# A change to a kernel

A Trainium2 kernel in raw Bass. Each change is traced through the code before it is run; then its result is given, and at the end why.

## The inputs

From the reference program:

~~~python
kernel_name = 'mk_adaln_ffn_d1_seqx_r2_4e7306'
~~~

The reference program's inputs, by name, type and shape:

~~~text
x: float32 [16, 512, 1024]
cond_1024: float32 [16, 512]
L0_cond_W3: float32 [512, 1024]
L0_cond_b3: float32 [1024]
L0_cond_W2: float32 [1024, 1024]
L0_cond_b2: float32 [1024]
L0_ffn_W_base: float32 [1024, 1024]
L0_ffn_b_base: float32 [1024]
L0_ffn_A_s: float32 [1024, 16]
L0_ffn_B_s: float32 [16, 1024]
L0_ffn_A_r: float32 [6, 1024, 16]
L0_ffn_B_r: float32 [6, 16, 1024]
L0_ffn_W_router: float32 [1024, 6]
L0_ffn_b_router: float32 [6]
~~~

## The kernel

This version passes the check below. Parts that the changes do not touch are left out, as marked.

~~~python
from contextlib import ExitStack
import concourse.bass as bass
from concourse import mybir
F32 = mybir.dt.float32
F32R = mybir.dt.float32r
ALU = mybir.AluOpType
ACT = mybir.ActivationFunctionType
AX = mybir.AxisListType
P = 128
NPROD = 7
H = 4
G11, G22, G12, G21 = range(4)
ONTO = (2, 3, 4, 6)
BATCH_OF = {G11: 0, G21: 0, G12: 1, G22: 1}
HALF_OF = {G11: 0, G21: 1, G12: 0, G22: 1}
C11, C12, C22, C21 = range(4)
GB, GA = range(2)
Q11, Q12, Q21, Q22 = range(4)
def adaln_ffn(nc, xT, condT, w3, w2, b2, wbase, bbase, acat, bcat, brouter, outT, E, R):
    NB, K, _, T = xT.shape
    NP = NB // 2
    D = K * P
    QK = w3.shape[1]
    AC = P
    assert E + (E + 1) * R <= AC
    TT = T // P
    HALF = K // 2
    OPS = NPROD * H
    LAST = NP - 1
    ALL = 2 * NP
    y_dram = nc.dram_tensor("y_scratch", (NB, K, P, T), F32, kind="Internal").ap()
    hw_dram = nc.dram_tensor("hw_scratch", (NB, AC, T), F32, kind="Internal").ap()
    logits_dram = nc.dram_tensor("logits_scratch", (NB, E, T), F32, kind="Internal").ap()
    gates_dram = nc.dram_tensor("gates_scratch", (NB, E, T), F32, kind="Internal").ap()
    with ExitStack() as ctx:
        def sb(name, shape, dt=F32, stack=ctx):
            return stack.enter_context(nc.sbuf_tensor(name, shape, dt))
        def sem(name):
            return ctx.enter_context(nc.semaphore(name))
        act_hi = sb("act_hi", [P, 2 * H, T], F32R)
        act_lo = sb("act_lo", [P, 2 * H, T], F32R)
        src = sb("src", [P, 4 * H, T])
# ... lines 43 to 47 left out
        buf1 = sb("buf1", [P, H, T])
# ... lines 49 to 52 left out
        w3_raw = sb("w3_raw", [P, 2, QK, D // 2], F32, early)
        r11 = sb("r11", [P, H, T], F32, early)
        r12 = sb("r12", [P, H, T], F32, early)
        sb("early_pad1", [P, 3 * H, T], F32, early)
        zeros = sb("zeros", [P, T], mybir.dt.bfloat16, early)
        cond_b3 = sb("cond_b3", [P, QK * NB + K], F32, early)
        cond_sb = cond_b3[:, 0:QK * NB].rearrange("p (k b) -> p k b", b=NB)
# ... lines 60 to 84 left out
        b2_sb = sb("b2_sb", [P, K], F32, stage1)
        qn = sb("qn", [P, K, NB], F32, stage1)
        vsum = sb("vsum", [P, 4 * H], F32, stage1)
        shift = sb("shift", [P, 4 * H], F32, stage1)
        shift2 = sb("shift2", [P, H], F32, stage1)
        sb("pad8", [P, T - K - K * NB - 9 * H], F32, stage1)
# ... lines 91 to 97 left out
        rank = sb("rank", [P, TT, E], F32, stage1)
        lmax = sb("lmax", [P, TT], F32, stage1)
        den = sb("den", [P, TT], F32, stage1)
        bb_sb = sb("bb_sb", [P, K], F32, stage1)
# ... lines 102 to 119 left out
        ps = ctx.enter_context(nc.psum_tensor("ps", [P, 8, T], F32))
        Z_BANK = 4
        H_BANK = {GA: 6, GB: 7}
        WARM_BANK = HALF
        q_banks = [ps[:, h * HALF:(h + 1) * HALF, 0:NB] for h in range(2)]
        warm_set = sem("warm_set")
        cond_loaded = sem("cond_loaded")
        bias_loaded = sem("bias_loaded")
        w3_loaded = [sem(f"w3_loaded{n}") for n in range(2 * QK)]
        w2_loaded = [sem(f"w2_loaded{n}") for n in range(3 * H)]
        q_sum = sem("q_sum")
        q_biased = sem("q_biased")
        q_ready = sem("q_ready")
        first_hi_done = sem("first_hi_done")
        w2_hi_done = sem("w2_hi_done")
        s4_hi_done = sem("s4_hi_done")
        s3_hi_done = sem("s3_hi_done")
        a22_hi_done = sem("a22_hi_done")
        w2_lo_done = sem("w2_lo_done")
        s2_hi_done = sem("s2_hi_done")
        s1_hi_done = sem("s1_hi_done")
        s1_made = sem("s1_made")
        s2_made = sem("s2_made")
        s4_made = sem("s4_made")
        s3_made = sem("s3_made")
        const_step = sem("const_step")
        grow_set = sem("grow_set")
        x_loaded = [sem(f"x_loaded{t}") for t in range(4 * H)]
        first_x_rest = sem("first_x_rest")
        first_w2_rest = sem("first_w2_rest")
        first_mean = sem("first_mean")
        x_scaled = {q: sem(f"x_scaled{q}") for q in (G11, G22, G21)}
        shift_made = [sem(f"shift_made{q}") for q in ("a1", "b2", "t1", "a2")]
        shift2_made = sem("shift2_made")
        t1_made = sem("t1_made")
        t2_made = sem("t2_made")
        t3_made = sem("t3_made")
        t4_made = sem("t4_made")
        hi_done = sem("hi_done")
        lo_done = sem("lo_done")
        op_used = sem("op_used")
        bank_done = sem("bank_done")
        p0_copied = sem("p0_copied")
        u2_copied = sem("u2_copied")
        u4_copied = sem("u4_copied")
        c11_done = sem("c11_done")
        relu_done = sem("relu_done")
        c12_done = sem("c12_done")
        c22_done = sem("c22_done")
        c21_done = sem("c21_done")
# ... lines 170 to 205 left out
        lr_lo_done = sem("lr_lo_done")
        lr_done = sem("lr_done")
        c11_low = sem("c11_low")
        c11_out = sem("c11_out")
        x12_loaded = [sem(f"x12_loaded{j}") for j in range(H)]
        x22_added = sem("x22_added")
        x21_added = sem("x21_added")
        last_half_stored = sem("last_half_stored")
        def slot(g, n, k):
            return H * ((g + n) % 2) + k
        def op_no(g, n, k):
            return OPS * g + H * n + k + 1
        def used_no(g, n, k):
            return (H - 1) * (NPROD * g + n) + k + 1
        def group_no(g, n, j):
            return OPS * g + H * n + j + 1
        def four(g, j):
            return H * g + j + 1
        def scaled_no(i, k):
            return H * i + k + 1
        def y_no(i, c, j):
            return 4 * H * i + H * c + j + 1
        def gate_no(i, w):
            return 2 * i + w + 1
        def loads(g, q, n=0):
            if g < NP:
                return 16 * (g + 1)
            return 16 * (NP + {G11: 1, G21: 1, G12: 3, G22: 2}[q] * (g - NP) + n + 1)
        tile = lambda q, k: H * q + k
        STEPS = 10
        WB_ORDER = (0, 1, 3, 2, 4, 5, 6)
        wb_no = lambda n, k: H * WB_ORDER.index(n) + k + 1
        block = ctx.enter_context(nc.Block())
        @block.sync
        def _(sp):
            def load_x(i, q, k):
                sp.dma_start(src[:, tile(q, k), :], xT[2 * i + BATCH_OF[q], H * HALF_OF[q] + k]
                             ).then_inc(x_loaded[tile(q, k)], 16)
            def load_y(p, q, k):
                if q == G11:
                    sp.wait_ge(buf1_stored[k], 16 * (2 * p + 1))
                elif q == G12:
                    sp.wait_ge(buf1_stored[k], 16 * (2 * p + 2))
                elif q == G22:
                    sp.wait_ge(buf3_stored[k], 16 * (p + 1))
                else:
                    sp.wait_ge(buf2_stored[k], 16 * (p + 1))
                sp.dma_start(src[:, tile(q, k), :], y_dram[2 * p + BATCH_OF[q], H * HALF_OF[q] + k]
                             ).then_inc(x_loaded[tile(q, k)], 16)
            def load_next(i, q, k):
                if i < LAST:
                    load_x(i + 1, q, k)
                else:
                    load_y(0, q, k)
            def load_w3(h, k):
                sp.dma_start(w3_raw[:, h, k], w3[h, k]).then_inc(w3_loaded[h * QK + k], 16)
            def load_w2(q, raw, k):
                sp.dma_start(raw[:, k, :], w2[q // 2, H * (q % 2) + k]).then_inc(w2_loaded[H * min(q, Q21) + k], 16)
            def load_quadrant(out, q, done):
                first = K * (q // 2) + H * (q % 2)
                sp.dma_start(out, wbase[first:first + H].rearrange("k p w -> p k w")).then_inc(done, 16)
            def store_logits(i, w):
                sp.wait_ge(h_copied, gate_no(i, w))
                sp.dma_start(logits_dram[2 * i + (w == GB)], h_sb[w][0:E, :]).then_inc(logits_stored, 16)
            def load_logits(i, w):
                n = gate_no(i, w)
                sp.wait_ge(logits_stored, 16 * n)
                if n > 1:
                    sp.wait_ge(exp_done, n - 1)
                sp.dma_start(logits[:], logits_dram[2 * i + (w == GB)].rearrange("e (p t) -> p e t", t=TT)
                             ).then_inc(logits_loaded, 16)
            def store_gates(i, w):
                sp.wait_ge(gates_ready, gate_no(i, w))
                sp.dma_start(gates_dram[2 * i + (w == GB)].rearrange("e (p t) -> p e t", t=TT), wtok[:]
                             ).then_inc(gates_stored, 16)
            def load_grow(i, w):
                n = gate_no(i, w)
                sp.wait_ge(gates_stored, 16 * n)
                if n > 1:
                    sp.wait_ge(hw_ready, n - 1)
                else:
                    sp.wait_ge(grow_set, 2)
                for e in range(E):
                    sp.dma_start(grow[E + e * R:E + (e + 1) * R, :],
                                 gates_dram[2 * i + (w == GB), e].partition_broadcast(R)).then_inc(grow_loaded, 16)
            def store_hw(i, w):
                sp.wait_ge(hw_ready, gate_no(i, w))
                sp.dma_start(hw_dram[2 * i + (w == GB)], h_sb[w][:]).then_inc(hw_stored[w], 16)
            load_w3(0, 0)
            load_w3(0, 2)
            sp.dma_start(src[0:P // 2, tile(G11, 0), :], xT[0, 0, 0:P // 2]).then_inc(x_loaded[tile(G11, 0)], 16)
            sp.dma_start(r11[0:P // 2, 0, :], w2[0, 0, 0:P // 2]).then_inc(w2_loaded[H * Q11], 16)
            load_w3(1, 0)
            load_w2(Q11, r11, 1)
            load_x(0, G11, 2)
            load_w3(1, 2)
            load_w3(1, 3)
            for k in range(2, H):
                load_w2(Q11, r11, k)
                if k + 1 < H:
                    load_x(0, G11, k + 1)
            for k in range(H):
                load_x(0, G21, k)
                load_w2(Q12, r12, k)
            for k in range(H):
                load_x(0, G12, k)
            for k in range(H):
                load_x(0, G22, k)
# ... lines 314 to 320 left out
            def store_c11(i, j):
                sp.wait_ge(relu_done, four(i, j))
                sp.dma_start(y_dram[2 * i, j], buf1[:, j, :]).then_inc(buf1_stored[j], 16)
            def pair(i):
                last = i == LAST
# ... lines 326 to 360 left out
                for k in range(H):
                    sp.wait_ge(lo_done, op_no(i, 5, k))
                    load_next(i, G11, k)
                    if k == 0 and i > 0:
                        load_grow(i - 1, GA)
                    if k > 0:
                        sp.wait_ge(c12_done, four(i, k - 1))
                        sp.dma_start(y_dram[2 * i + 1, k - 1], buf1[:, k - 1, :]).then_inc(buf1_stored[k - 1], 16)
                sp.wait_ge(c12_done, four(i, H - 1))
                sp.dma_start(y_dram[2 * i + 1, H - 1], buf1[:, H - 1, :]).then_inc(buf1_stored[H - 1], 16)
                if last:
                    sp.wait_ge(wb_s1, H)
# ... lines 373 to 397 left out
            def load_ha(p):
                if p == 0:
                    sp.wait_ge(y_used, y_no(LAST, C21, H - 1))
                else:
                    sp.wait_ge(bank_done, group_no(NP + p - 1, 6, H - 1))
                sp.wait_ge(hw_stored[GA], 16 * (p + 1))
                sp.dma_start(ha_raw[:], hw_dram[2 * p]).then_inc(ha_loaded, 16)
            def load_hb(p):
                if p > 0:
                    sp.wait_ge(bank_done, group_no(NP + p - 1, 5, H - 1))
                    sp.wait_ge(hw_stored[GB], 16 * (p + 1))
                else:
                    sp.wait_ge(hw_stored[GB], 16 * NP)
                sp.dma_start(hb_raw[:], hw_dram[2 * p + 1]).then_inc(hb_loaded, 16)
            def load_hd(p):
                if p > 0:
                    sp.wait_ge(lr_lo_done, 3 * p)
                else:
                    sp.wait_ge(c21_done, four(LAST, H - 1))
                sp.dma_start(hd[:], hw_dram[2 * p]).then_inc(hd_loaded, 16)
            def pair2(p):
# ... lines 419 to 434 left out
                for k in range(H):
                    sp.wait_ge(lo_done, op_no(g, 3, k))
                    sp.dma_start(src[:, tile(G12, k), :], xT[2 * p, k]).then_inc(x_loaded[tile(G12, k)], 16)
                    if k == 1 and p == 0:
                        store_gates(LAST, GB)
# ... lines 440 to 443 left out
                for k in range(H):
                    sp.wait_ge(lo_done, op_no(g, 4, k))
                    sp.dma_start(src[:, tile(G22, k), :], xT[2 * p, H + k]).then_inc(x_loaded[tile(G22, k)], 16)
                for j in range(H):
                    sp.wait_ge(c11_out, four(p, j))
                    sp.dma_start(outT[2 * p, j], buf1[:, j, :]).then_inc(buf1_stored[j], 16)
                    sp.dma_start(src[:, tile(G12, j), :], xT[2 * p + 1, H + j]).then_inc(x_loaded[tile(G12, j)], 16)
                for j in range(H):
                    sp.wait_ge(buf1_stored[j], 16 * (2 * g + 1))
                    sp.dma_start(buf1[:, j, :], xT[2 * p + 1, j]).then_inc(x12_loaded[j], 16)
                if p == 0:
                    store_gates(LAST, GA)
                if more:
                    for k in range(H):
                        sp.wait_ge(lo_done, op_no(g, 5, k))
                        load_y(p + 1, G11, k)
                    if p == 0:
                        load_grow(LAST, GA)
# ... lines 462 to 464 left out
                for j in range(H):
                    sp.wait_ge(c12_done, four(g, j))
                    sp.dma_start(outT[2 * p + 1, j], buf1[:, j, :]).then_inc(buf1_stored[j], 16)
                if more:
                    for k in range(H):
# ... lines 470 to 487 left out
            for j in range(H):
                sp.wait_ge(buf1_stored[j], 16 * 2 * ALL)
                sp.wait_ge(buf2_stored[j], 16 * ALL)
                sp.wait_ge(buf3_stored[j], 16 * ALL)
        @block.gpsimd
        def _(pool):
            nc.gpsimd.memset(earlier[:], 0.0).then_inc(const_step, 1)
            nc.gpsimd.memset(grow[:], 1.0).then_inc(grow_set, 1)
            pool.wait_ge(grow_set, 1)
            nc.gpsimd.memset(grow[0:E, :], 0.0).then_inc(grow_set, 1)
            pool.wait_ge(const_step, 1)
            for e in range(1, E):
                nc.gpsimd.memset(earlier[:, e, 0:e], 1.0).then_inc(const_step, 1)
            def shift_of(i, q, ks=range(H)):
                for k in ks:
                    if q == G12:
                        pool.wait_ge(t1_made, four(i, k))
                    else:
                        pool.wait_ge(x_scaled[q], scaled_no(i, k))
                at = slice(H * q + ks[0], H * q + ks[0] + len(ks))
                nc.gpsimd.tensor_scalar(shift[:, at], vsum[:, at], 1.0 / T, None,
                                        ALU.mult).then_inc(shift_made[q], len(ks))
            def shift2_of(i, ks=range(H)):
                k = ks[-1]
                pool.wait_ge(shift_made[G22], four(i, k))
                pool.wait_ge(shift_made[G12], four(i, k))
                nc.gpsimd.tensor_tensor(shift2[:, ks[0]:k + 1], shift[:, H * G22 + ks[0]:H * G22 + k + 1],
                                        shift[:, H * G12 + ks[0]:H * G12 + k + 1], ALU.subtract
                                        ).then_inc(shift2_made, len(ks))
            def w2_high(n, raw, k):
                nc.gpsimd.tensor_copy(w_hi[:, n, k, :], raw[:, k, :]).then_inc(w2_hi_done, 1)
            for k in range(H):
                pool.wait_ge(w2_loaded[H * Q12 + k], 16)
                w2_high(1, r12, k)
            for k in range(H):
                shift_of(0, G21, (k,))
            for k in range(H):
                shift_of(0, G22, (k,))
            for k in range(H):
                shift_of(0, G12, (k,))
                shift2_of(0, (k,))
            for i in range(1, NP):
                shift_of(i, G22)
                shift_of(i, G11)
                shift_of(i, G12)
                shift2_of(i)
                shift_of(i, G21)
        @block.scalar
        def _(act):
            def x_scale(i, q, k):
                t = tile(q, k)
                act.wait_ge(x_loaded[t], 16 * (i + 1))
                if i == 0:
                    act.wait_ge(q_ready, 1 + HALF_OF[q])
                    if t == tile(G11, 0):
                        act.wait_ge(first_x_rest, 16)
                nc.scalar.activation(src[:, t, :], src[:, t, :], ACT.Identity,
                                     scale=qn[:, H * HALF_OF[q] + k, 2 * i + BATCH_OF[q]:2 * i + BATCH_OF[q] + 1],
                                     accum_out=vsum[:, t:t + 1]).then_inc(x_scaled[q], 1)
            def free(g, n, k):
                if k < H - 1:
                    act.wait_ge(op_used, used_no(g, n, k) - 2 * (H - 1))
                else:
                    act.wait_ge(bank_done, group_no(g, n, H - 1) - 2 * H)
            def high(g, n, k, first=False):
                func, source, shifted = ACT.Copy, src, False
                if n == 2:
                    source, t = buf3, k
                else:
                    q = {0: G11, 1: G21, 3: G12, 4: G22, 5: G11, 6: G21}[n]
                    t = tile(q, k)
                if n == 2:
                    act.wait_ge(t2_made, four(g, k))
                elif n == 5:
# ... lines 562 to 569 left out
                else:
                    act.wait_ge(x_loaded[t], loads(g, q))
                    func = ACT.Copy if n == 0 else ACT.Relu
                if not first:
                    free(g, n, k)
                if shifted:
                    nc.scalar.activation(act_hi[:, slot(g, n, k), :], source[:, t, :], ACT.Identity,
                                         bias=shift[:, t:t + 1]).then_inc(hi_done, 1)
                else:
                    nc.scalar.activation(act_hi[:, slot(g, n, k), :], source[:, t, :], func).then_inc(hi_done, 1)
            def y_high(i, c, j):
                func = ACT.Copy
# ... lines 582 to 593 left out
                else:
                    act.wait_ge(a_made, 1)
                buf = {C11: buf1, C12: buf1, C22: buf3, C21: buf2}[c]
                nc.scalar.activation(yhi[:, (y_no(i, c, j) - 1) % 2, :], buf[:, j, :], func).then_inc(yhi_done, 1)
            def copy_p0(g, j):
                act.wait_ge(bank_done, group_no(g, 0, j))
                if g > 0:
                    act.wait_ge(buf1_stored[j], 16 * 2 * g)
                if 0 < g <= NP:
                    act.wait_ge(y_used, y_no(g - 1, C12, j))
                nc.scalar.activation(buf1[:, j, :], ps[:, j, :], ACT.Copy).then_inc(p0_copied, 1)
            def copy_u2(g, j):
                act.wait_ge(bank_done, group_no(g, 2, j))
                if g > 0:
                    act.wait_ge(buf2_stored[j], 16 * g)
                if 0 < g <= NP:
                    act.wait_ge(y_used, y_no(g - 1, C21, j))
                nc.scalar.activation(buf2[:, j, :], ps[:, j, :], ACT.Copy).then_inc(u2_copied, 1)
            def copy_u4(g, j):
                act.wait_ge(bank_done, group_no(g, 3, j))
                if g == 0:
                    nc.scalar.activation(src[:, tile(G12, j), :], ps[:, j, :], ACT.Copy).then_inc(u4_copied, 1)
                    return
                act.wait_ge(t4_made, four(g, j))
                act.wait_ge(t3_made, four(g, j))
                act.wait_ge(lo_done, op_no(g, 2, j))
                nc.scalar.activation(buf3[:, j, :], ps[:, j, :], ACT.Copy).then_inc(u4_copied, 1)
            def relu(i, j):
                act.wait_ge(c11_done, four(i, j))
                nc.scalar.activation(buf1[:, j, :], buf1[:, j, :], ACT.Relu).then_inc(relu_done, 1)
            def c12(i, j):
                act.wait_ge(bank_done, group_no(i, 4, j))
                act.wait_ge(buf1_stored[j], 16 * (2 * i + 1))
                act.wait_ge(y_used, y_no(i, C11, j))
                nc.scalar.activation(buf1[:, j, :], ps[:, j, :], ACT.Relu, bias=b2_sb[:, j:j + 1]
                                     ).then_inc(c12_done, 1)
            def copy_h(i, w):
                act.wait_ge(y_used, y_no(i, C22 if w == GB else C21, H - 1))
                if i > 0:
                    act.wait_ge(hw_stored[w], 16 * i)
                nc.scalar.activation(h_sb[w][:], ps[0:AC, H_BANK[w], :], ACT.Copy).then_inc(h_copied, 1)
            def exponent(i, w):
                act.wait_ge(shift_ready, gate_no(i, w))
                nc.scalar.activation(ex[:], logits[:], ACT.Exp).then_inc(exp_done, 1)
            def first_hi(k):
                act.wait_ge(first_mean, k + 1)
                nc.scalar.activation(act_hi[:, slot(0, 0, k), :], src[:, tile(G11, k), :], ACT.Identity,
                                     bias=shift[:, tile(G11, k):tile(G11, k) + 1]).then_inc(hi_done, 1)
            def first_w2(k):
                act.wait_ge(w2_loaded[H * Q11 + k], 16)
                if k == 0:
                    act.wait_ge(first_w2_rest, 16)
                nc.scalar.activation(w_hi[:, 0, k, :], r11[:, k, :], ACT.Copy).then_inc(first_hi_done, 1)
            act.dma_start(cond_b3[:], condT).then_inc(cond_loaded, 16)
            act.dma_start(w3_raw[:, 0, 1], w3[0, 1]).then_inc(w3_loaded[1], 16)
            act.dma_start(w3_raw[:, 0, 3], w3[0, 3]).then_inc(w3_loaded[3], 16)
            act.dma_start(src[P // 2:P, tile(G11, 0), :], xT[0, 0, P // 2:P]).then_inc(first_x_rest, 16)
            act.dma_start(r11[P // 2:P, 0, :], w2[0, 0, P // 2:P]).then_inc(first_w2_rest, 16)
            act.dma_start(src[:, tile(G11, 1), :], xT[0, 1]).then_inc(x_loaded[tile(G11, 1)], 16)
            act.dma_start(w3_raw[:, 1, 1], w3[1, 1]).then_inc(w3_loaded[QK + 1], 16)
            for k in range(H):
                x_scale(0, G11, k)
                first_w2(k)
                first_hi(k)
            x_scale(0, G21, 0)
            for k in range(1, H):
                x_scale(0, G21, k)
                high(0, 1, k - 1, True)
            high(0, 1, H - 1, True)
            for k in range(H):
                x_scale(0, G22, k)
            for j in range(H):
                copy_p0(0, j)
            def sum_high(n, raw, k):
                act.wait_ge(s2_made if n == 2 else s1_made, k + 1)
                nc.scalar.activation(w_hi[:, n, k, :], raw[:, k, :], ACT.Copy
                                     ).then_inc(s2_hi_done if n == 2 else s1_hi_done, 1)
            for k in range(H):
                sum_high(2, s2, k)
# ... lines 673 to 693 left out
            def s3_high(k):
                act.wait_ge(s3_made, k + 1)
                nc.scalar.activation(w_hi[:, 5, k, :], r21[:, k, :], ACT.Copy).then_inc(s3_hi_done, 1)
            def pair(i):
# ... lines 698 to 708 left out
                if i == 0:
# ... lines 710 to 748 left out
                    for k in range(H):
                        x_scale(1, G11, k)
                    y_high(0, C22, 1)
                    high(1, 0, 0)
# ... lines 753 to 817 left out
            def lr_high_a(p):
                act.wait_ge(ha_loaded, 16 * (p + 1))
                if p > 0:
                    act.wait_ge(bank_done, group_no(NP + p - 1, 6, H - 1))
                nc.scalar.activation(ha_hi[:], ha_raw[:], ACT.Copy).then_inc(lr_hi_done, 1)
            def lr_high_b(p):
                act.wait_ge(hb_loaded, 16 * (p + 1))
                if p > 0:
                    act.wait_ge(bank_done, group_no(NP + p - 1, 5, H - 1))
                else:
                    act.wait_ge(gates_ready, 2 * NP)
                nc.scalar.activation(hb_hi[:], hb_raw[:], ACT.Copy).then_inc(lr_hi_done, 1)
            def lr_high_d(p):
                act.wait_ge(hd_made, p + 1)
                act.wait_ge(lr_done, four(p, H - 1))
                nc.scalar.activation(ha_hi[:], hd[:], ACT.Copy).then_inc(lr_hi_done, 1)
# ... lines 834 to 891 left out
        def _(dve):
            def condition(h):
                part = qn[:, h * HALF:(h + 1) * HALF, :]
                bias = b3_sb[:, h * HALF:(h + 1) * HALF].unsqueeze(2).to_broadcast([P, HALF, NB])
                dve.wait_ge(q_sum, h + 1)
                nc.vector.tensor_tensor(part, q_banks[h], bias, ALU.add).then_inc(q_biased, 1)
                dve.wait_ge(q_biased, h + 1)
                nc.vector.tensor_scalar(part, part, 0.0, float(T), ALU.max, ALU.mult).then_inc(q_ready, 1)
            def first_w2_low(k):
                dve.wait_ge(first_hi_done, k + 1)
                nc.vector.tensor_tensor(w_lo[:, 0, k, :], r11[:, k, :], w_hi[:, 0, k, :].bitcast(F32),
                                        ALU.subtract).then_inc(w2_lo_done, 1)
# ... lines 904 to 917 left out
            def low(g, n, k):
                s = slot(g, n, k)
                if n == 2:
                    source = buf3[:, k, :]
                else:
                    t = tile({0: G11, 1: G21, 3: G12, 4: G22, 5: G11, 6: G21}[n], k)
                    source = src[:, t, :]
                dve.wait_ge(hi_done, op_no(g, n, k))
                if g < NP and n in (0, 1, 3, 4):
                    nc.vector.scalar_tensor_tensor(act_lo[:, s, :], source, shift[:, t:t + 1],
                                                   act_hi[:, s, :].bitcast(F32), ALU.add,
                                                   ALU.subtract).then_inc(lo_done, 1)
                elif g >= NP and n in (1, 4):
                    nc.vector.scalar_tensor_tensor(act_lo[:, s, :], source, 0.0, act_hi[:, s, :].bitcast(F32),
                                                   ALU.max, ALU.subtract).then_inc(lo_done, 1)
                else:
                    nc.vector.tensor_tensor(act_lo[:, s, :], source, act_hi[:, s, :].bitcast(F32),
                                            ALU.subtract).then_inc(lo_done, 1)
            def t1(g, k):
                t, a = tile(G12, k), tile(G11, k)
                if g < NP:
                    dve.wait_ge(x_loaded[t], 16 * (g + 1))
                    dve.wait_ge(x_scaled[G11], scaled_no(g, k))
                    nc.vector.scalar_tensor_tensor(src[:, t, :], src[:, t, :], qn[:, k, 2 * g + 1:2 * g + 2],
                                                   src[:, a, :], ALU.mult, ALU.subtract,
                                                   accum_out=vsum[:, t:t + 1]).then_inc(t1_made, 1)
                else:
                    dve.wait_ge(x_loaded[t], loads(g, G12))
                    dve.wait_ge(x_loaded[a], loads(g, G11))
                    nc.vector.tensor_tensor(src[:, t, :], src[:, t, :], src[:, a, :], ALU.subtract
                                            ).then_inc(t1_made, 1)
            def t2(g, k):
                dve.wait_ge(t1_made, four(g, k))
                if g > 0:
                    dve.wait_ge(buf3_stored[k], 16 * g)
                if 0 < g <= NP:
                    dve.wait_ge(y_used, y_no(g - 1, C22, k))
                if g < NP:
                    dve.wait_ge(shift2_made, four(g, k))
                    nc.vector.scalar_tensor_tensor(buf3[:, k, :], src[:, tile(G22, k), :], shift2[:, k:k + 1],
                                                   src[:, tile(G12, k), :], ALU.add, ALU.subtract
                                                   ).then_inc(t2_made, 1)
                else:
                    dve.wait_ge(x_loaded[tile(G22, k)], loads(g, G22))
                    nc.vector.scalar_tensor_tensor(buf3[:, k, :], src[:, tile(G22, k), :], 0.0,
                                                   src[:, tile(G12, k), :], ALU.max, ALU.subtract).then_inc(t2_made, 1)
            def t3(g, k):
                t = tile(G11, k)
                dve.wait_ge(t2_made, four(g, k))
                if g < NP:
                    nc.vector.scalar_tensor_tensor(src[:, t, :], buf3[:, k, :], shift[:, t:t + 1], src[:, t, :],
                                                   ALU.subtract, ALU.subtract).then_inc(t3_made, 1)
                else:
                    nc.vector.tensor_tensor(src[:, t, :], buf3[:, k, :], src[:, t, :], ALU.subtract
                                            ).then_inc(t3_made, 1)
            def t4(g, k):
                dve.wait_ge(lo_done, op_no(g, 1, k))
                if g < NP:
                    t = tile(G21, k)
                    nc.vector.scalar_tensor_tensor(src[:, t, :], src[:, t, :], shift[:, t:t + 1], buf3[:, k, :],
                                                   ALU.add, ALU.subtract).then_inc(t4_made, 1)
                else:
                    nc.vector.scalar_tensor_tensor(src[:, tile(G21, k), :], src[:, tile(G21, k), :], 0.0,
                                                   buf3[:, k, :], ALU.max, ALU.subtract).then_inc(t4_made, 1)
            def add_bank(bank, bias, buf, done):
                nc.vector.scalar_tensor_tensor(buf, ps[:, bank, :], bias, buf, ALU.add, ALU.add).then_inc(done, 1)
            def c11(g, j):
                dve.wait_ge(p0_copied, four(g, j))
                dve.wait_ge(bank_done, group_no(g, 1, j))
                bias = b2_sb if g < NP else bb_sb
                add_bank(Z_BANK + (j % 2 if g > 0 else j), bias[:, j:j + 1], buf1[:, j, :], c11_done)
            def c22(g, j):
                dve.wait_ge(u4_copied, four(g, j))
                dve.wait_ge(bank_done, group_no(g, 5, j))
                bias = b2_sb if g < NP else bb_sb
                if g == 0:
                    dve.wait_ge(t4_made, j + 1)
                    nc.vector.scalar_tensor_tensor(buf3[:, j, :], ps[:, j, :], bias[:, H + j:H + j + 1],
                                                   src[:, tile(G12, j), :], ALU.add, ALU.add).then_inc(c22_done, 1)
                else:
                    add_bank(j, bias[:, H + j:H + j + 1], buf3[:, j, :], c22_done)
            def c21(g, j):
                dve.wait_ge(u2_copied, four(g, j))
                dve.wait_ge(bank_done, group_no(g, 6, j))
                bias = b2_sb if g < NP else bb_sb
                add_bank(j, bias[:, H + j:H + j + 1], buf2[:, j, :], c21_done)
            def y_low(i, c, j):
                if c == C11:
# ... lines 1006 to 1012 left out
                dve.wait_ge(yhi_done, y_no(i, c, j))
                y = {C11: buf1, C12: buf1, C22: buf3, C21: buf2}[c][:, j, :]
                lo = {C11: buf1_lo, C12: buf1_lo, C22: buf3_lo, C21: buf2_lo}[c][:, j, :]
                hi = yhi[:, (y_no(i, c, j) - 1) % 2, :].bitcast(F32)
# ... lines 1017 to 1024 left out
            def gate_logits(i, w):
                n = gate_no(i, w)
                dve.wait_ge(logits_loaded, 16 * n)
                tok = by_token(logits)
                nc.vector.tensor_tensor(tok, tok, br_sb[:, :].unsqueeze(1).to_broadcast(over_experts),
                                        ALU.add).then_inc(gate_step, 1)
                dve.wait_ge(gate_step, STEPS * (n - 1) + 1)
                nc.vector.reduce_max(lmax[:], tok, axis=AX.X).then_inc(gate_step, 1)
                dve.wait_ge(gate_step, STEPS * (n - 1) + 2)
                nc.vector.tensor_tensor(tok, tok, lmax[:, :].unsqueeze(2).to_broadcast(over_experts),
                                        ALU.subtract).then_inc(shift_ready, 1)
            def gate_weights(i, w):
                n = gate_no(i, w)
                step = [2]
                def then_next(ins):
                    step[0] += 1
                    ins.then_inc(gate_step, 1)
                    dve.wait_ge(gate_step, STEPS * (n - 1) + step[0])
# ... lines 1043 to 1046 left out
                then_next(nc.vector.tensor_tensor(gates, gates, den[:, :].unsqueeze(2).to_broadcast(over_experts),
                                                  ALU.mult))
                other = gates.unsqueeze(2).to_broadcast(pairs)
                own = gates.unsqueeze(3).to_broadcast(pairs)
                then_next(nc.vector.tensor_tensor(beats[:], other, own, ALU.is_gt))
                then_next(nc.vector.tensor_tensor(ties[:], other, own, ALU.is_equal))
                then_next(nc.vector.tensor_tensor(
                    ties[:], ties[:], earlier[:, :, :].unsqueeze(1).to_broadcast(pairs), ALU.mult))
                then_next(nc.vector.tensor_tensor(beats[:], beats[:], ties[:], ALU.add))
                then_next(nc.vector.reduce_sum(rank[:], beats[:], axis=AX.X))
                if n > 1:
                    dve.wait_ge(gates_stored, 16 * (n - 1))
                nc.vector.scalar_tensor_tensor(by_token(wtok), rank[:], 1.5, gates, ALU.is_lt, ALU.mult
                                               ).then_inc(gates_ready, 1)
                assert step[0] == STEPS
            def gate_apply(i, w):
                n = gate_no(i, w)
                h = h_sb[w]
                dve.wait_ge(grow_loaded, 16 * E * n)
                nc.vector.tensor_tensor(h[:], h[:], grow[:], ALU.mult).then_inc(hw_ready, 1)
            nc.vector.memset(zeros[:], 0.0).then_inc(warm_set, 1)
            dve.wait_ge(cond_loaded, 16)
            condition(0)
            def first_shift(k):
                t = tile(G11, k)
                dve.wait_ge(x_scaled[G11], scaled_no(0, k))
                nc.vector.tensor_scalar(shift[:, t:t + 1], vsum[:, t:t + 1], 1.0 / T, None,
                                        ALU.mult).then_inc(first_mean, 1)
            for k in range(H):
                first_shift(k)
                first_w2_low(k)
                low(0, 0, k)
            condition(1)
            for k in range(H):
                w2_low(1, r12, (k,))
                if k > 0:
                    low(0, 1, k - 1)
            t1(0, 0)
            low(0, 1, H - 1)
            for k in range(1, H):
                t1(0, k)
            def sums(k):
                dve.wait_ge(w2_loaded[H * Q21 + k], 32)
                nc.vector.tensor_tensor(s12[:, k, :], r21[:, k, :], r22[:, k, :], ALU.add).then_inc(s1_made, 1)
                dve.wait_ge(s1_made, k + 1)
                nc.vector.tensor_tensor(s2[:, k, :], s12[:, k, :], r11[:, k, :], ALU.subtract).then_inc(s2_made, 1)
            sums(0)
# ... lines 1094 to 1147 left out
            def wb_low(n, k):
                dve.wait_ge(wb_hi_done, wb_no(n, k))
                nc.vector.tensor_tensor(w_lo[:, n, k, :], wl_raw[:, 2 if n == 3 else n, k, :],
                                        w_hi[:, n, k, :].bitcast(F32), ALU.subtract).then_inc(wb_lo_done, 1)
            def wb_sum_1(k):
                dve.wait_ge(wl_loaded[2], 16)
                dve.wait_ge(wh_loaded[2], 16)
                nc.vector.tensor_tensor(wl_raw[:, 2, k, :], wl_raw[:, 2, k, :], wh_raw[:, 2, k, :],
                                        ALU.add).then_inc(wb_s1, 1)
            def wb_sum_2(k):
                dve.wait_ge(wb_lo_done, wb_no(3, k))
                dve.wait_ge(wh_loaded[2], 32)
                nc.vector.tensor_tensor(wl_raw[:, 2, k, :], wl_raw[:, 2, k, :], wh_raw[:, 2, k, :],
                                        ALU.subtract).then_inc(wb_s2, 1)
            def wb_sum_4(k):
                dve.wait_ge(wb_s2, k + 1)
                dve.wait_ge(wl_loaded[4], 16)
                nc.vector.tensor_tensor(wl_raw[:, 4, k, :], wl_raw[:, 4, k, :], wl_raw[:, 2, k, :],
                                        ALU.subtract).then_inc(wb_s4, 1)
            def wb_sum_3(k):
                dve.wait_ge(wl_loaded[5], 16)
                dve.wait_ge(wh_loaded[5], 16)
                nc.vector.tensor_tensor(wl_raw[:, 5, k, :], wl_raw[:, 5, k, :], wh_raw[:, 5, k, :],
                                        ALU.subtract).then_inc(wb_s3, 1)
# ... lines 1172 to 1263 left out
            def lr_low_a(p):
                dve.wait_ge(lr_hi_done, 3 * p + 1)
                nc.vector.tensor_tensor(ha_lo[:], ha_raw[:], ha_hi[:].bitcast(F32),
                                        ALU.subtract).then_inc(lr_lo_done, 1)
            def lr_low_b(p):
                dve.wait_ge(hb_loaded, 16 * (p + 1))
                dve.wait_ge(hd_loaded, 16 * (p + 1))
                nc.vector.tensor_tensor(hd[:], hd[:], hb_raw[:], ALU.subtract).then_inc(hd_made, 1)
                dve.wait_ge(hd_made, p + 1)
                dve.wait_ge(lr_hi_done, 3 * p + 2)
                nc.vector.tensor_tensor(hb_lo[:], hb_raw[:], hb_hi[:].bitcast(F32),
                                        ALU.subtract).then_inc(lr_lo_done, 1)
            def lr_low_d(p):
                dve.wait_ge(lr_hi_done, 3 * p + 3)
                nc.vector.tensor_tensor(ha_lo[:], hd[:], ha_hi[:].bitcast(F32), ALU.subtract).then_inc(lr_lo_done, 1)
            def c11_add_low(p, j):
                dve.wait_ge(c11_done, four(NP + p, j))
                dve.wait_ge(lr_done, four(p, j))
                nc.vector.tensor_tensor(buf1[:, j, :], ps[:, Z_BANK + j % 2, :], buf1[:, j, :],
                                        ALU.add).then_inc(c11_low, 1)
            def c11_add_x(p, j):
                dve.wait_ge(c11_low, four(p, j))
                dve.wait_ge(x_loaded[tile(G12, j)], loads(NP + p, G12, 1))
                nc.vector.tensor_tensor(buf1[:, j, :], src[:, tile(G12, j), :], buf1[:, j, :],
                                        ALU.add).then_inc(c11_out, 1)
            def c12_out(p, j):
                dve.wait_ge(bank_done, group_no(NP + p, 4, j))
                dve.wait_ge(x12_loaded[j], 16 * (p + 1))
                add_bank(j, bb_sb[:, j:j + 1], buf1[:, j, :], c12_done)
            def u4_add_x(p, j):
                dve.wait_ge(u4_copied, four(NP + p, j))
                dve.wait_ge(x_loaded[tile(G12, j)], loads(NP + p, G12, 2))
                nc.vector.tensor_tensor(buf3[:, j, :], src[:, tile(G12, j), :], buf3[:, j, :],
                                        ALU.add).then_inc(x22_added, 1)
            def u2_add_x(p, j):
                dve.wait_ge(u2_copied, four(NP + p, j))
                dve.wait_ge(x_loaded[tile(G22, j)], loads(NP + p, G22, 1))
                nc.vector.tensor_tensor(buf2[:, j, :], src[:, tile(G22, j), :], buf2[:, j, :],
                                        ALU.add).then_inc(x21_added, 1)
# ... lines 1303 to 1396 left out
        def _(pe):
            def three(out, wh, wl, a_h, a_l, start, stop, onto=False):
                nc.tensor.matmul(out, wh, a_h, start=start, stop=False, skip_group_check=onto)
                nc.tensor.matmul(out, wh, a_l, start=False, stop=False, skip_group_check=onto)
                return nc.tensor.matmul(out, wl, a_h, start=False, stop=stop, skip_group_check=onto)
            def project(h, ks):
                for k in ks:
                    pe.wait_ge(w3_loaded[h * QK + k], 16)
                    for m in range(HALF):
                        mm = nc.tensor.matmul(ps[:, h * HALF + m, 0:NB],
                                              w3_raw[:, h, k, m * P:(m + 1) * P], cond_sb[:, k, :],
                                              start=(k == 0), stop=(k == QK - 1))
                if k == QK - 1:
                    mm.then_inc(q_sum, 1)
            def warm(count):
                for _ in range(count):
                    nc.tensor.matmul(ps[:, WARM_BANK, :], zeros[:, 0:P], zeros[:], start=True, stop=True)
            pe.wait_ge(warm_set, 1)
            warm(7)
            pe.wait_ge(cond_loaded, 16)
            project(0, range(QK))
            warm(6)
            project(1, (0,))
            def bank_free(g, n, j):
                if n == 0:
                    if g > 0:
                        pe.wait_ge(c21_done, four(g - 1, j))
                elif n == 1:
                    if g == 0:
                        pe.wait_ge(q_ready, 2)
                    elif j >= 2:
                        pe.wait_ge(c11_done, four(g, j - 2))
                    elif g == 1:
                        pe.wait_ge(c11_done, H)
                    elif g <= NP:
                        pe.wait_ge(c11_done, four(g - 1, j + 2))
                    else:
                        pe.wait_ge(c11_low, four(g - NP - 1, j + 2))
                elif n == 2:
                    pe.wait_ge(p0_copied, four(g, j))
                elif n == 3:
                    pe.wait_ge(u2_copied, four(g, j))
                elif n == 4:
                    pe.wait_ge(u4_copied, four(g, j))
                elif n == 5:
                    pe.wait_ge(c12_done, four(g, j))
                else:
                    pe.wait_ge(c22_done, four(g, j))
            def group(g, n, j, low_rank=None):
                bank_free(g, n, j)
                bank = j if n != 1 else Z_BANK + j % 2
                cols = slice(j * P, (j + 1) * P)
                for k in range(H):
                    if j == 0:
# ... lines 1451 to 1453 left out
                        elif g == NP:
                            pe.wait_ge(wb_lo_done, wb_no(n, k))
                    s = slot(g, n, k)
                    mm = three(ps[:, bank, :], w_hi[:, n, k, cols], w_lo[:, n, k, cols], act_hi[:, s, :],
                               act_lo[:, s, :], k == 0 and n not in ONTO, k == H - 1 and low_rank is None, n in ONTO)
                    if j == H - 1 and k < H - 1:
                        mm.then_inc(op_used, 1)
                if low_rank is not None:
                    f, count, hi, lo = low_rank
                    if j == 0:
# ... lines 1464 to 1468 left out
            def first_groups(n):
                onto = n in ONTO
                for k in range(H):
                    pe.wait_ge(lo_done, op_no(0, n, k))
                    pe.wait_ge(w2_lo_done, H * n + k + 1)
                    for j in range(H):
# ... lines 1475 to 1477 left out
                        mm = three(ps[:, Z_BANK + j if n == 1 else j, :], w_hi[:, n, k, cols], w_lo[:, n, k, cols],
                                   act_hi[:, slot(0, n, k), :], act_lo[:, slot(0, n, k), :], k == 0 and not onto,
                                   k == H - 1, onto)
                        if k == H - 1:
# ... lines 1482 to 1526 left out
            def low_rank_c11(p, j):
                if j == 0:
                    if p == 0:
                        pe.wait_ge(low_done, 1)
                    pe.wait_ge(lr_lo_done, 3 * p + 1)
                if j < 2:
                    pe.wait_ge(c11_done, four(NP + p, j + 2))
                else:
                    pe.wait_ge(c11_low, four(p, j - 2))
                cols = slice(j * P, (j + 1) * P)
                three(ps[:, Z_BANK + j % 2, :], low_hi[:, cols], low_lo[:, cols], ha_hi[:, :], ha_lo[:, :],
                      True, True).then_inc(lr_done, 1)
# ... lines 1539 to 1559 left out
def kernel(x, cond_1024, L0_cond_W3, L0_cond_b3, L0_cond_W2, L0_cond_b2, L0_ffn_W_base, L0_ffn_b_base, L0_ffn_A_s,
# ... lines 1561 to 1565 left out
    x, cond, w3, b3, w2, b2, wbase, bbase, a_s, b_s, a_r, b_r, w_router, b_router = (
        np.asarray(a) for a in (x, cond_1024, L0_cond_W3, L0_cond_b3, L0_cond_W2, L0_cond_b2, L0_ffn_W_base,
                                L0_ffn_b_base, L0_ffn_A_s, L0_ffn_B_s, L0_ffn_A_r, L0_ffn_B_r, L0_ffn_W_router,
                                L0_ffn_b_router))
# ... lines 1570 to 1592 left out
    args = [nc.dram_tensor(n, a.shape, mb.dt.from_np(a.dtype), kind="ExternalInput").ap() for n, a in arrays.items()]
    out = nc.dram_tensor("outT", (nb, k, P, t), mb.dt.from_np(x.dtype), kind="ExternalOutput").ap()
# ... lines 1595 to 1598 left out
~~~

## The check

Each version is built for the chip and then run in the instruction-level simulator with its race detector on. The run must end, and the outputs must be finite and agree with the reference within bounds. A version can fail by a data race, a semaphore race, a deadlock, NaN or inf, wrong values, a read of memory that it has not written, or a refusal by the build. The simulator fills memory that was never written with NaN and refuses most reads of bytes that still belong to an earlier tile. The race detector takes semaphore waits and drains, with what follows from them, as order. Queue order serves between TensorE's matmuls and transposes, except in the row-tile case below; on another engine it does not order a compute instruction's write after an earlier compute instruction's read, whatever the distance. It also counts as data races, when nothing orders them, two engines on one PSUM bank and 32-partition quadrant, reads included; two matmuls from different row tiles of one tiling mode into one bank and quadrant; and two Pool instructions in which different Q7 cores both read or both write the same 16 partitions, the cores being counted from each operand's start partition. A wait on an engine's compute instruction covers its earlier compute instructions. Most reads of SBUF or PSUM bytes last written under another tensor's name are refused, padding included.

## Change 1, to the kernel above

~~~diff
--- before.py
+++ after.py
@@ -147,7 +147,10 @@
         x_loaded = [sem(f"x_loaded{t}") for t in range(4 * H)]
         first_x_rest = sem("first_x_rest")
         first_w2_rest = sem("first_w2_rest")
+        first_sum = sem("first_sum")
         first_mean = sem("first_mean")
+        act_ready = sem("act_ready")
+        first_scaled = sem("first_scaled")
         x_scaled = {q: sem(f"x_scaled{q}") for q in (G11, G22, G21)}
         shift_made = [sem(f"shift_made{q}") for q in ("a1", "b2", "t1", "a2")]
         shift2_made = sem("shift2_made")
@@ -221,8 +224,8 @@
             return OPS * g + H * n + j + 1
         def four(g, j):
             return H * g + j + 1
-        def scaled_no(i, k):
-            return H * i + k + 1
+        def scaled_no(i, q, k):
+            return H * i + k + 1 - (q == G11)
         def y_no(i, c, j):
             return 4 * H * i + H * c + j + 1
         def gate_no(i, w):
@@ -292,7 +295,7 @@
                 sp.wait_ge(hw_ready, gate_no(i, w))
                 sp.dma_start(hw_dram[2 * i + (w == GB)], h_sb[w][:]).then_inc(hw_stored[w], 16)
             load_w3(0, 0)
-            load_w3(0, 2)
+            load_w3(0, 1)
             sp.dma_start(src[0:P // 2, tile(G11, 0), :], xT[0, 0, 0:P // 2]).then_inc(x_loaded[tile(G11, 0)], 16)
             sp.dma_start(r11[0:P // 2, 0, :], w2[0, 0, 0:P // 2]).then_inc(w2_loaded[H * Q11], 16)
             load_w3(1, 0)
@@ -503,7 +506,7 @@
                     if q == G12:
                         pool.wait_ge(t1_made, four(i, k))
                     else:
-                        pool.wait_ge(x_scaled[q], scaled_no(i, k))
+                        pool.wait_ge(x_scaled[q], scaled_no(i, q, k))
                 at = slice(H * q + ks[0], H * q + ks[0] + len(ks))
                 nc.gpsimd.tensor_scalar(shift[:, at], vsum[:, at], 1.0 / T, None,
                                         ALU.mult).then_inc(shift_made[q], len(ks))
@@ -539,8 +542,6 @@
                 act.wait_ge(x_loaded[t], 16 * (i + 1))
                 if i == 0:
                     act.wait_ge(q_ready, 1 + HALF_OF[q])
-                    if t == tile(G11, 0):
-                        act.wait_ge(first_x_rest, 16)
                 nc.scalar.activation(src[:, t, :], src[:, t, :], ACT.Identity,
                                      scale=qn[:, H * HALF_OF[q] + k, 2 * i + BATCH_OF[q]:2 * i + BATCH_OF[q] + 1],
                                      accum_out=vsum[:, t:t + 1]).then_inc(x_scaled[q], 1)
@@ -645,13 +646,23 @@
                     act.wait_ge(first_w2_rest, 16)
                 nc.scalar.activation(w_hi[:, 0, k, :], r11[:, k, :], ACT.Copy).then_inc(first_hi_done, 1)
             act.dma_start(cond_b3[:], condT).then_inc(cond_loaded, 16)
-            act.dma_start(w3_raw[:, 0, 1], w3[0, 1]).then_inc(w3_loaded[1], 16)
+            act.dma_start(w3_raw[:, 0, 2], w3[0, 2]).then_inc(w3_loaded[2], 16)
             act.dma_start(w3_raw[:, 0, 3], w3[0, 3]).then_inc(w3_loaded[3], 16)
             act.dma_start(src[P // 2:P, tile(G11, 0), :], xT[0, 0, P // 2:P]).then_inc(first_x_rest, 16)
             act.dma_start(r11[P // 2:P, 0, :], w2[0, 0, P // 2:P]).then_inc(first_w2_rest, 16)
             act.dma_start(src[:, tile(G11, 1), :], xT[0, 1]).then_inc(x_loaded[tile(G11, 1)], 16)
             act.dma_start(w3_raw[:, 1, 1], w3[1, 1]).then_inc(w3_loaded[QK + 1], 16)
-            for k in range(H):
+            act.wait_ge(warm_set, 1)
+            nc.scalar.activation(lmax[:, 0:1], zeros[:, 0:1], ACT.Identity).then_inc(act_ready, 1)
+            act.wait_ge(x_loaded[tile(G11, 0)], 16)
+            act.wait_ge(first_x_rest, 16)
+            nc.scalar.activation(buf1[:, 0, :], src[:, tile(G11, 0), :], ACT.Identity,
+                                 accum_out=vsum[:, tile(G11, 0):tile(G11, 0) + 1]).then_inc(first_sum, 1)
+            act.wait_ge(first_mean, 1)
+            nc.scalar.activation(act_hi[:, slot(0, 0, 0), :], buf1[:, 0, :], ACT.Identity, scale=qn[:, 0, 0:1],
+                                 bias=shift[:, tile(G11, 0):tile(G11, 0) + 1]).then_inc(hi_done, 1)
+            first_w2(0)
+            for k in range(1, H):
                 x_scale(0, G11, k)
                 first_w2(k)
                 first_hi(k)
@@ -937,7 +948,10 @@
                 t, a = tile(G12, k), tile(G11, k)
                 if g < NP:
                     dve.wait_ge(x_loaded[t], 16 * (g + 1))
-                    dve.wait_ge(x_scaled[G11], scaled_no(g, k))
+                    if scaled_no(g, G11, k) > 0:
+                        dve.wait_ge(x_scaled[G11], scaled_no(g, G11, k))
+                    else:
+                        dve.wait_ge(first_scaled, 1)
                     nc.vector.scalar_tensor_tensor(src[:, t, :], src[:, t, :], qn[:, k, 2 * g + 1:2 * g + 2],
                                                    src[:, a, :], ALU.mult, ALU.subtract,
                                                    accum_out=vsum[:, t:t + 1]).then_inc(t1_made, 1)
@@ -1067,12 +1081,19 @@
             nc.vector.memset(zeros[:], 0.0).then_inc(warm_set, 1)
             dve.wait_ge(cond_loaded, 16)
             condition(0)
+            dve.wait_ge(first_sum, 1)
+            nc.vector.tensor_scalar(shift[:, tile(G11, 0):tile(G11, 0) + 1], vsum[:, tile(G11, 0):tile(G11, 0) + 1],
+                                    qn[:, 0, 0:1], 1.0 / T, ALU.mult, ALU.mult).then_inc(first_mean, 1)
+            nc.vector.tensor_scalar(src[:, tile(G11, 0), :], src[:, tile(G11, 0), :], qn[:, 0, 0:1], None,
+                                    ALU.mult).then_inc(first_scaled, 1)
             def first_shift(k):
                 t = tile(G11, k)
-                dve.wait_ge(x_scaled[G11], scaled_no(0, k))
+                dve.wait_ge(x_scaled[G11], scaled_no(0, G11, k))
                 nc.vector.tensor_scalar(shift[:, t:t + 1], vsum[:, t:t + 1], 1.0 / T, None,
                                         ALU.mult).then_inc(first_mean, 1)
-            for k in range(H):
+            low(0, 0, 0)
+            first_w2_low(0)
+            for k in range(1, H):
                 first_shift(k)
                 first_w2_low(k)
                 low(0, 0, k)
@@ -1412,10 +1433,10 @@
                 for _ in range(count):
                     nc.tensor.matmul(ps[:, WARM_BANK, :], zeros[:, 0:P], zeros[:], start=True, stop=True)
             pe.wait_ge(warm_set, 1)
-            warm(7)
+            warm(10)
             pe.wait_ge(cond_loaded, 16)
             project(0, range(QK))
-            warm(6)
+            warm(8)
             project(1, (0,))
             def bank_free(g, n, j):
                 if n == 0:
~~~

### Trace

1. The diff by hunk.
   - New semaphores `first_sum`, `act_ready`, `first_scaled`.
   - `scaled_no(i, q, k)` is one lower for G11.
   - The queues of `w3[0,1]` and `w3[0,2]` are swapped.
   - Pool's `shift_of` uses the new signature.
   - `x_scale` loses its `first_x_rest` wait.
   - ACT prologue: a tiny activation `zeros` -> `lmax[:, 0:1]`; an unscaled copy of tile 0 into `buf1[:, 0, :]` with its sum in `vsum`; `act_hi` slot 0 made from `buf1` with scale `qn` and bias `shift`; the loop starts at 1.
   - `t1` waits on `first_scaled` for g=0, k=0.
   - DVE prologue: `shift` from `vsum * qn / T`, an in-place scale of `src` tile 0, then `low(0, 0, 0)` before `first_w2_low(0)`; the loop starts at 1.
   - PE: `warm(10)` and `warm(8)`.

2. The `w3` swap. `load_w3(0, 1)` increments `w3_loaded[0*QK+1]`, and the ACT DMA of `w3[0, 2]` increments `w3_loaded[2]`. `project` waits on `w3_loaded[h * QK + k]` for 16. Each of the two semaphores still has one increment of 16, paired with its own slice.

3. Warm matmuls. They write `WARM_BANK = HALF` from `zeros`, after `warm_set`. `project(0, ...)` uses banks 0 to HALF-1, and `project(1, (0,))` starts in bank HALF with `start=True` after the warms. Only TensorE touches that bank then, in queue order. `condition(0)` reads banks below HALF. The count alters time only.

4. Counting `x_scaled[G11]`. In pair 0 only k = 1, 2, 3 call `x_scale(0, G11, k)`, giving values 1, 2, 3. `scaled_no(0, G11, k)` gives 1, 2, 3 for those. For i=1, k=0 it gives 4, which is the fourth increment; k=3 gives 7. For G22 and G21 nothing changes. For g=0, k=0 the value is 0, and `t1` takes the `first_scaled` branch, which the DVE scale increments once. The counts agree.

5. `first_mean`. The new DVE instruction supplies 1 and `first_shift(1..3)` supply 2, 3, 4. `first_hi(k)` waits for `k + 1`. That matches.

6. Deadlock. ACT waits for `warm_set`, the two tile-0 DMAs, then `first_mean` 1. DVE sets `zeros` first, passes `condition(0)` (PE only needs `cond_loaded` and the w3 loads), and waits on `first_sum`, which ACT issues without waiting for `q_ready`. DVE then raises `first_mean`; ACT raises `hi_done` 1 and then `first_hi_done` 1; DVE's `low(0, 0, 0)` and `first_w2_low(0)` wait on those two in that order. No cycle appears.

7. ACT's early operands. `zeros` is ordered by `warm_set`. The `lmax` column written has its next printed writer in `reduce_max` on DVE, well after DVE's wait on `first_sum`, which covers ACT's earlier instruction. Whether `lmax` shares bytes with an early tensor lies partly in left-out allocation lines. The sum needs both halves of tile 0: the waits `x_loaded[tile(G11, 0)]` 16 and `first_x_rest` 16 stand in front of it, which makes up for the wait removed in `x_scale`.

8. `buf1[:, 0, :]` as staging. ACT writes it, then reads it on the same engine. Between them is `act.wait_ge(first_mean, 1)`, and DVE raises that only after `dve.wait_ge(first_sum, 1)`, so write and read are ordered. The next writer, `copy_p0(0, 0)`, waits on `bank_done`. The PE group needs `lo_done` for slot 0, and `low` waits on `hi_done` 1, so the earlier read is ordered too.

9. ACT's reads of `qn[:, 0, 0:1]` and `shift`. ACT does not wait on `q_ready` here. It does wait on `first_mean` 1 from a DVE instruction that follows `condition(0)`; a wait on an engine's compute instruction covers its earlier compute instructions. So ACT's reads are ordered.

10. DVE's own read of `qn`: is it ordered after the write? The last instruction of `condition(0)` is `nc.vector.tensor_scalar(part, part, 0.0, float(T), ALU.max, ALU.mult).then_inc(q_ready, 1)`, which writes `qn[:, 0:HALF, :]`. The next DVE instruction takes `qn[:, 0, 0:1]` as pointer scalar. Between them stands only `dve.wait_ge(first_sum, 1)`. `first_sum` comes from an ACT activation that waits on `warm_set`, `x_loaded` and `first_x_rest`, with no `q_ready` in front of it. So nothing carries the completion of the `qn` write back to DVE.
   The Trainium skill, on VectorE, states that its drain does not make a same-engine read after write safe, and that a `[P,1]` value used as the very next op's scalar operand was read stale in every trial; a semaphore wait is one remedy. The old path had one: `x_scale` waited on `q_ready` and DVE waited on `x_scaled`. This change removed that chain for tile 0. The access is unordered.

11. DVE's in-place scale of `src` tile 0. Its read of the data and its overwrite come after `first_sum`, so the DMA writes and the ACT read are ordered. Its `qn` read has the same missing `q_ready`. Does the following `low(0, 0, 0)` see the scaled tile? `low` does `dve.wait_ge(hi_done, 1)`, then reads `src[:, 0, :]`. `hi_done` 1 comes from the ACT instruction gated by `first_mean`, and `first_mean` is raised by the instruction before the scale. ACT reads `buf1`, so it never waits on `first_scaled`. Thus `hi_done` 1 says nothing about the scale being complete. The only wait on `first_scaled` is in `t1`, called later.
   Scale and `low` are neighbours in the DVE queue, one writing the full `[128, T]` tile and the other reading it, with no wait that covers the write. This is a second unordered read after write. The shift column read by `low` is ordered, through `first_mean` and `hi_done`.

12. Arithmetic and legality. `vsum * qn * (1/T)` equals the former mean up to rounding, as does `qn*x + shift`; one pointer scalar with an immediate is a legal `tensor_scalar`, and all operands start at partition 0. Rounding differences between ACT's fused form and DVE's two-step form land in `act_lo`, which subtracts the actual `act_hi`.

13. Weighing. Counts, DMA pairings and the wait graph hold. Two DVE pairs lack order whatever the schedule: `qn` from `condition(0)` to the new shift instruction (and the scale), and `src` tile 0 from the scale to `low(0, 0, 0)`. A stale value could also give wrong numbers, but the detector judges order by waits and would meet the `qn` pair first, during the opening instructions. The forecast is a data race on `qn`, with the `src` tile race next in line.

Verdict before the run: it fails with a data race (chance of passing: 5 in 100).

### Result

The version failed with a data race.

~~~text
RaceCondition: Single-core race (core 0)
READ(qn) without proper synchronization with prior op WRITE(qn) which is DVE instruction #3, but this READ is only synchronized with DVE instructions through #2.
Prior Instruction I-5162 : DVE TensorScalarPtr wait:S[q_biased]>=1 out=[dt.float32@qn_set:[[128, 128], [1, 64]]] in=[dt.float32@qn_set:[[128, 128], [1, 64]], 0, 512] op0=AluOpType.max reverse0=False op1=AluOpType.mult reverse1=False apply_transpose=False is_tensor_scalar_addr=False is_scalar_tensor_tensor=False is_tensor_tensor_scan=False negate_second_output=False  update:S[q_ready]++1
Current Instruction I-5164 : DVE TensorScalarPtr wait:S[first_sum]>=1 out=[dt.float32@shift_set:[[16, 128], [1, 1]]] in=[dt.float32@vsum_set:[[16, 128], [1, 1]], dt.float32@qn_set:[[128, 128], [1, 1]], 0.001953125] op0=AluOpType.mult reverse0=False op1=AluOpType.mult reverse1=False apply_transpose=False is_tensor_scalar_addr=False is_scalar_tensor_tensor=False is_tensor_tensor_scan=False negate_second_output=False  update:S[first_mean]++1
~~~

## Trying a fix

Step 10 found this: I-5162 is the qn write of condition(0), DVE instruction #3, raising q_ready; I-5164 makes shift after first_sum alone, synchronized only through #2. It needs q_ready 1. Step 11's src race, scale to low(0, 0, 0), needs first_scaled 1.

~~~diff
--- before.py
+++ after.py
@@ -1082,4 +1082,5 @@
             dve.wait_ge(cond_loaded, 16)
             condition(0)
+            dve.wait_ge(q_ready, 1)
             dve.wait_ge(first_sum, 1)
             nc.vector.tensor_scalar(shift[:, tile(G11, 0):tile(G11, 0) + 1], vsum[:, tile(G11, 0):tile(G11, 0) + 1],
@@ -1092,4 +1093,5 @@
                 nc.vector.tensor_scalar(shift[:, t:t + 1], vsum[:, t:t + 1], 1.0 / T, None,
                                         ALU.mult).then_inc(first_mean, 1)
+            dve.wait_ge(first_scaled, 1)
             low(0, 0, 0)
             first_w2_low(0)
~~~

The q_ready wait orders the qn write before both new DVE readers, and through first_mean before the ACT reader. The first_scaled wait orders the in-place scale before low(0, 0, 0). Both semaphores are raised by earlier DVE instructions, so no cycle or count change arises. What remains is a fault hidden in left-out lines, such as the bytes under lmax or buf1, or a small numerical shift; both look unlikely. Chance of passing: 88 in 100.

The patched version passed the check.

The pass confirms that the two waits leave no race the detector reports. It does not prove the `first_scaled` line by itself, since no run tested either hunk alone, and the patched version was not run on a chip. The patch cures the fault and keeps the change. A `q_ready` wait on ACT before its sum would also order `qn`, but would hold the sum back.

## Why change 1 failed

The check and the Trainium skill's VectorE page give the rule: queue order does not make a DVE read after a DVE write safe; a semaphore wait that covers the write does. Before the change, `x_scale` waited on `q_ready` and `first_shift(0)` on `x_scaled[G11]`, and that DVE instruction read no `qn` itself.

A chip might be harmed: that page measured a `[P,1]` `tensor_reduce` result, used as the next op's scalar with no semaphore between, read stale in every trial. Here the wait on `first_sum` may hold the read back long enough, but nothing guarantees it. This pair on a chip: not run.

The trace in hindsight. The forecast was right, and step 10 decided it. Step 11's second race is not in the message and no run showed it alone; its missing wait follows from the code, and the patched version has `dve.wait_ge(first_scaled, 1)` before `low(0, 0, 0)`. Its claim "The only wait on `first_scaled` is in `t1`" holds in the printed lines of the failing version. Recounted: `x_scaled[G11]` is 1 to 3 in pair 0 and 4 at i=1, k=0, as step 4 says; `first_mean` reaches 4, as step 5 says. Step 7 left the sharing of `lmax` bytes to omitted lines; the patched version keeps that write, so the check accepts it.

To carry over. When an instruction on an engine other than TensorE reads what an earlier instruction of that engine wrote, check that a drain or a wait orders the two. The wait may be on the write itself, on a later compute instruction of that engine, or on something that itself waited for one of these. A semaphore raised by a path that waited for none of them does not order that write.
